# Pooled tiles reordered, transposes split by token column, and two images normalised on the scalar engine

A Trainium2 kernel in raw Bass, reviewed for correctness before it was run.

## The reference

~~~python
import numpy as np
import jax
import jax.numpy as jnp
def _softmax(x, axis=-1):
    return jax.nn.softmax(x, axis=axis)
def _gelu(x):
    return jax.nn.gelu(x, approximate=True)
def _silu(x):
    return jax.nn.silu(x)
def _sigmoid(x):
    return jax.nn.sigmoid(x)
def _layernorm(x, axis=-1, eps=1e-05):
    m = jnp.mean(x, axis=axis, keepdims=True)
    v = jnp.var(x, axis=axis, keepdims=True)
    return (x - m) / jnp.sqrt(v + eps)
def _scatter_add(tgt, idx, src, axis=0):
    return tgt.at[idx].add(src)
def _segment_sum(src, seg, n):
    return jax.ops.segment_sum(src, seg, n)
kernel_name = 'mk_conv_preact_d1_conv_nchw512_r4_39bca0'
def setup_inputs(seed: int=0):
    np.random.seed(seed)
    _w = jnp.asarray
    def _rec_inputs():
        import jax
        import jax.numpy as jnp
        _gk = jax.random.key(seed)
        x = -0.000125 + 0.9999 * jax.random.normal(jax.random.fold_in(_gk, 1), (4, 128, 32, 32), jnp.float32)
        return x
    x = _rec_inputs()
    def _L0_conv_setup():
        import jax, jax.numpy as jnp
        import numpy as np
        WS = 2
        NH = 8
        def window_attn(x, Wqkv, bqkv, scale, ws=WS, nh=NH):
            B, H, W, C = x.shape
            hg, wg = (H // ws, W // ws)
            hd = C // nh
            xw = x.reshape(B, hg, ws, wg, ws, C).transpose(0, 1, 3, 2, 4, 5)
            qkv = (xw @ Wqkv + bqkv).reshape(B, hg * wg, ws * ws, 3, nh, hd)
            q, k, v = jnp.transpose(qkv, (3, 0, 1, 4, 2, 5))
            attn = jax.nn.softmax(jnp.einsum('bgnqd,bgnkd->bgnqk', q, k) * scale, axis=-1)
            o = jnp.einsum('bgnqk,bgnkd->bgnqd', attn, v)
            o = o.transpose(0, 1, 3, 2, 4).reshape(B, hg, wg, ws, ws, C)
            return o.transpose(0, 1, 3, 2, 4, 5).reshape(B, H, W, C)
        key = jax.random.key(seed)
        k1, k2, k3, k4, k5 = jax.random.split(key, 5)
        B, C, H, W = (4, 128, 32, 32)
        x = jax.random.normal(k1, (B, C, H, W), dtype=jnp.float32)
        Wqkv = jax.random.normal(k2, (C, 3 * C), dtype=jnp.float32) * 0.02
        bqkv = jax.random.normal(k3, (3 * C,), dtype=jnp.float32) * 0.02
        Wproj = jax.random.normal(k4, (C, C), dtype=jnp.float32) * 0.02
        bproj = jax.random.normal(k5, (C,), dtype=jnp.float32) * 0.02
        return {'x': x, 'Wqkv': Wqkv, 'bqkv': bqkv, 'Wproj': Wproj, 'bproj': bproj}
    _L0_conv_all = _L0_conv_setup()
    _L0_conv_in = {k: v for k, v in _L0_conv_all.items() if k in ('Wqkv', 'bqkv', 'Wproj', 'bproj')}
    del _L0_conv_all
    return {'x': x, 'L0_conv_Wqkv': _L0_conv_in['Wqkv'], 'L0_conv_bqkv': _L0_conv_in['bqkv'], 'L0_conv_Wproj': _L0_conv_in['Wproj'], 'L0_conv_bproj': _L0_conv_in['bproj']}
def reference(x, L0_conv_Wqkv, L0_conv_bqkv, L0_conv_Wproj, L0_conv_bproj):
    import jax
    import jax.numpy as jnp
    def _L0_conv_ref(x, Wqkv, bqkv, Wproj, bproj):
        import jax, jax.numpy as jnp
        import numpy as np
        WS = 2
        NH = 8
        def window_attn(x, Wqkv, bqkv, scale, ws=WS, nh=NH):
            B, H, W, C = x.shape
            hg, wg = (H // ws, W // ws)
            hd = C // nh
            xw = x.reshape(B, hg, ws, wg, ws, C).transpose(0, 1, 3, 2, 4, 5)
            qkv = (xw @ Wqkv + bqkv).reshape(B, hg * wg, ws * ws, 3, nh, hd)
            q, k, v = jnp.transpose(qkv, (3, 0, 1, 4, 2, 5))
            attn = jax.nn.softmax(jnp.einsum('bgnqd,bgnkd->bgnqk', q, k) * scale, axis=-1)
            o = jnp.einsum('bgnqk,bgnkd->bgnqd', attn, v)
            o = o.transpose(0, 1, 3, 2, 4).reshape(B, hg, wg, ws, ws, C)
            return o.transpose(0, 1, 3, 2, 4, 5).reshape(B, H, W, C)
        B, C, H, W = x.shape
        scale = (C // NH) ** (-0.5)
        xr = x.reshape(B, H, W, C)
        g = window_attn(xr, Wqkv, bqkv, scale) @ Wproj + bproj
        l = xr.reshape(B, C, H, W)
        l = l.reshape(B, C, H // 2, 2, W // 2, 2).mean(axis=(3, 5))
        h, w = (H // 2, W // 2)
        l = l.reshape(B, h, w, C)
        l = window_attn(l, Wqkv, bqkv, scale)
        l = l.reshape(B, C, h, w)
        px = jnp.pad(l, ((0, 0), (0, 0), (1, 0), (0, 0)), mode='reflect')
        lx = 0.5 * (px[:, :, :-1, :] + px[:, :, 1:, :])
        py = jnp.pad(l, ((0, 0), (0, 0), (0, 0), (0, 1)), mode='reflect')
        ly = 0.5 * (py[..., :-1] + py[..., 1:])
        l = jax.image.resize(lx + ly, (B, C, H, W), method='bilinear')
        l = l.reshape(B, H, W, C)
        return (g + l).transpose(0, 3, 1, 2)
    def _gn(v, G=32, eps=1e-05):
        B_, C_, H_, W_ = v.shape
        g = v.reshape(B_, G, C_ // G, H_, W_)
        m = jnp.mean(g, axis=(2, 3, 4), keepdims=True)
        s = jnp.var(g, axis=(2, 3, 4), keepdims=True)
        return ((g - m) / jnp.sqrt(s + eps)).reshape(v.shape)
    def _ln_c(v, eps=1e-06):
        m = jnp.mean(v, axis=1, keepdims=True)
        s = jnp.var(v, axis=1, keepdims=True)
        return (v - m) / jnp.sqrt(s + eps)
    def _ln_t(v, eps=1e-05):
        m = jnp.mean(v, axis=-1, keepdims=True)
        s = jnp.var(v, axis=-1, keepdims=True)
        return (v - m) / jnp.sqrt(s + eps)
    def _to_tokens(v):
        B_, C_, H_, W_ = v.shape
        return v.reshape(B_, C_, H_ * W_).transpose(0, 2, 1)
    def _from_tokens(t, like):
        B_, C_, H_, W_ = like.shape
        return t.transpose(0, 2, 1).reshape(B_, C_, H_, W_)
    x = x + _L0_conv_ref(_gn(x), L0_conv_Wqkv, L0_conv_bqkv, L0_conv_Wproj, L0_conv_bproj)
    return x
_drawn_inputs = setup_inputs
def setup_inputs(seed=0):
    import zlib
    import numpy as np
    out = dict(_drawn_inputs(seed))
    spreads = {}
    factors = {'L0_conv_bproj': 2.777}
    for name, (base, spread) in spreads.items():
        noise = np.random.default_rng([zlib.crc32(name.encode()), seed]).standard_normal(out[name].shape)
        drawn = base * np.exp(spread * noise) if base else spread * noise
        out[name] = jnp.asarray(drawn.astype(out[name].dtype))
    for name, factor in factors.items():
        out[name] = (out[name] * factor).astype(out[name].dtype)
    return out
~~~

## The kernel before

This version passed the check below.

~~~python
from contextlib import ExitStack
import numpy as np
import concourse.bass as bass
from concourse import mybir
ALU = mybir.AluOpType
ACT = mybir.ActivationFunctionType
AX = mybir.AxisListType
F32 = mybir.dt.float32
BF16 = mybir.dt.bfloat16
B, C, H, W = 4, 128, 32, 32
PIX = H * W
P = 128
K = PIX // P
HEADS = 8
HD = C // HEADS
GROUP = 4
EPS = 1e-5
WIN = 4
TILE_W = 128
PAIRS = WIN * WIN
NS = PAIRS * HEADS
SCALE = HD ** -0.5
DVE_QUERIES = 3
POOL_QUERIES = WIN - DVE_QUERIES
VBUF = 3
HALVES = 2
CH = C // HALVES
TOK = CH * K
PH, PW = H // 2, W // 2
KL = PH * PW // P
TILES = [(0, 0), (0, 1), (1, 0), (None, 0), (1, 1), (None, 1), (2, 0), (2, 1), (3, 0), (3, 1)]
N = len(TILES)
POOLED = [n for n, t in enumerate(TILES) if t[0] is None]
FULL = [n for n, t in enumerate(TILES) if t[0] is not None]
STATS = [(0, 1), (1, 1), (2, 2)]
LAST = B - 1
STEPS = range(-1, N + 1)
MID = {-1: [("xt", 1, 0)], 2: [("xt", 2, 0)], 3: [("xt", 2, 1)], 4: [("xt", 3, 0)],
       5: [("xt", 3, 1)]}
LATE = {-1: [("mean", 2), ("xt", 1, 1), ("var", 2)], 0: [("lt", 0)], 2: [("lt", 1)], 4: [("out", 0, 0)], 5: [("out", 0, 1)],
        6: [("out", 1, 0)], 7: [("out", 1, 1)], 8: [("out", 2, 0)], 9: [("out", 2, 1), ("begin", LAST, 0), ("begin", LAST, 1)],
        10: [("end", LAST, 0), ("end", LAST, 1)]}
WARM = {0: 12, 2: 8}
PROLOGUE = [("mean", 0), ("var", 0), ("xt", 0, 0), ("xt", 0, 1), ("mean", 1), ("var", 1)]
JOBS = PROLOGUE + [j for s in STEPS for j in MID.get(s, []) + LATE.get(s, [])]
def jobs_of(kinds):
    return [j for j in JOBS if j[0] in kinds]
def resize_blocks():
    def blur(n, front):
        m = np.zeros((n, n))
        for i in range(n):
            other = (i - 1 if i else 1) if front else (i + 1 if i < n - 1 else n - 2)
            m[i, i] += 0.5
            m[i, other] += 0.5
        return m
    def double(n):
        m = np.zeros((2 * n, n))
        for i in range(n):
            m[2 * i, i] += 0.75
            m[2 * i, max(i - 1, 0)] += 0.25
            m[2 * i + 1, i] += 0.75
            m[2 * i + 1, min(i + 1, n - 1)] += 0.25
        return m
    up_y, up_x = double(PH), double(PW)
    r = np.kron(up_y @ blur(PH, True), up_x) + np.kron(up_y, up_x @ blur(PW, False))
    r = r.T.reshape(KL, P, K, P)
    used = [(k, l) for k in range(K) for l in range(KL) if r[l, :, k].any()]
    return used, np.stack([r[l, :, k] for k, l in used], 1).astype(np.float32)
def halved_scores(n):
    return n > 0
def halved_values(n):
    return n < N - 1
BLOCKS, RESIZE = resize_blocks()
def conv_attention_kernel(nc, x, w_qkv, b_qkv, w_proj, b_proj, resize, out):
    x_dram = x.rearrange("b c h w -> b c (h w)")
    out_dram = out.rearrange("b f h w -> b f (h w)")
    with ExitStack() as ctx:
        def sb(name, shape, dt=F32):
            return ctx.enter_context(nc.sbuf_tensor(name, shape, dt))
        def psum(name):
            return ctx.enter_context(nc.psum_tensor(name, [P, 512], F32))
        def sem(name):
            return ctx.enter_context(nc.semaphore(name))
        ident = sb("ident", [P, P])
        group_mean = sb("group_mean", [P, P])
        ones3 = sb("ones3", [3, P], BF16)
        half_pow = sb("half_pow", [P, B])
        w_sb = sb("w_sb", [P, 3 * C])
        wqk = sb("wqk", [P, 2, C])
        w_mix = sb("w_mix", [P, 3 * C])
        wqk_mix = sb("wqk_mix", [P, 2, C])
        wp_sb = sb("wp_sb", [P, C])
        resize_sb = sb("resize_sb", [P, len(BLOCKS), P])
        bias3 = sb("bias3", [3, 2 * C])
        minus = sb("minus", [3, 2])
        part = sb("part", [3, 2, 2 * C], BF16)
        rest = sb("rest", [3, 2 * C])
        bias_qk = sb("bias_qk", [3, 2 * C], BF16)
        bias_v = sb("bias_v", [P, 1])
        bias_p = sb("bias_p", [P, 1])
        x_sb = sb("x_sb", [P, B, PIX])
        xn = sb("xn", [P, B, PIX])
        bn = sb("bn", [P, B, 2, 6])
        mv = sb("mv", [P, B, 2])
        gstat = sb("gstat", [P, B, 2])
        dev = sb("dev", [P, B])
        dev2 = sb("dev2", [P, B])
        gvar = sb("gvar", [P, B])
        rstd = sb("rstd", [P, B])
        offset = sb("offset", [P, B])
        xt = sb("xt", [P, B, K * C])
        lt = sb("lt", [P, 2, 2 * KL * C])
        ot = sb("ot", [P, N, 512])
        out_sb = sb("out_sb", [P, B, PIX])
        q_sb = sb("q_sb", [P, 2, POOL_QUERIES * C])
        k_sb = sb("k_sb", [P, 2, WIN * C])
        v_sb = sb("v_sb", [P, VBUF, WIN * C])
        qk = sb("qk", [P, 2, PAIRS * C])
        pv = sb("pv", [P, 2, PAIRS * C])
        st_sb = sb("st_sb", [P, 2, TILE_W])
        row_max = sb("row_max", [P, 2, WIN * HEADS])
        shifted = sb("shifted", [P, 2, NS])
        expd = sb("expd", [P, 2, NS])
        denom = sb("denom", [P, 2, WIN * HEADS])
        inv = sb("inv", [P, 2, WIN * HEADS])
        q_ps = [psum("q_ps0"), psum("q_ps1")]
        k_ps = psum("k_ps")
        v_ps = psum("v_ps")
        sm_ps = [psum("sm_ps0"), psum("sm_ps1")]
        ot_ps = psum("ot_ps")
        job_ps = psum("job_ps")
        ST, SC, PR = slice(0, TILE_W), slice(TILE_W, TILE_W + NS), slice(2 * NS, 3 * NS)
        x0_rest = sem("x0_rest")
        x_loaded = [sem(f"x_loaded{b}") for b in range(B)]
        w_loaded, bias_loaded, bv_loaded, bp_loaded, wp_loaded, resize_loaded, mix_loaded = (
            sem("w_loaded"), sem("bias_loaded"), sem("bv_loaded"), sem("bp_loaded"), sem("wp_loaded"),
            sem("resize_loaded"), sem("mix_loaded"))
        out_stored = sem("out_stored")
        consts_set, consts_made = sem("consts_set"), sem("consts_made")
        minus_made, bias_step, bias_made = sem("minus_made"), sem("bias_step"), sem("bias_made")
        wqk_made = sem("wqk_made")
        bn_done, mv_done, dev_done, dev2_done = (
            sem("bn_done"), sem("mv_done"), sem("dev_done"), sem("dev2_done"))
        rstd_done, offset_done, xn_done = sem("rstd_done"), sem("offset_done"), sem("xn_done")
        k_made, q_made, kq_out, v_made, v_out = sem("k_made"), sem("q_made"), sem("kq_out"), sem("v_made"), sem("v_out")
        qk_dve, qk_pool, st_made, st_out, s_made = (
            sem("qk_dve"), sem("qk_pool"), sem("st_made"), sem("st_out"), sem("s_made"))
        max_done, shift_done, exp_done, denom_done, inv_done, prob_done = (
            sem("max_done"), sem("shift_done"), sem("exp_done"), sem("denom_done"), sem("inv_done"), sem("prob_done"))
        pv_dve, qk_halved, pv_halved, ot_made, ot_out = (
            sem("pv_dve"), sem("qk_halved"), sem("pv_halved"), sem("ot_made"), sem("ot_out"))
        job_made, job_act, job_dve = sem("job_made"), sem("job_act"), sem("job_dve")
        OUT_FIRST = jobs_of(("out",))[0]
        ACT_JOBS = jobs_of(("xt", "lt"))
        DVE_JOBS = jobs_of(("mean", "var", "out", "begin", "end"))
        def bank(job):
            if job in ACT_JOBS:
                return ot_ps if job == ("xt", 0, 1) else v_ps
            return k_ps if job in (("begin", LAST, 1), ("end", LAST, 1)) else job_ps
        def job_read(eng, job):
            if job in ACT_JOBS:
                eng.wait_ge(job_act, ACT_JOBS.index(job) + 1)
            else:
                eng.wait_ge(job_dve, DVE_JOBS.index(job) + 1)
        xt_view = xt[:, :, :].rearrange("f b (r s T w) -> f b r s T w", r=2, s=2, T=2)
        xt_rows = xt[:, :, :].rearrange("f b (n g m) -> f b g n m", g=2, m=8)
        ot_full = ot_ps[:, :].rearrange("f (k2 s i r c4) -> f s r i k2 c4", k2=4, s=2, i=8, r=2)
        ident_full = ident[:, :].rearrange("p (a b c) -> p a b c", a=8, b=4)
        ident_chan = ident[:, :].rearrange("p (a b c) -> p a b c", a=16, b=2)
        lt_view = lt[:, :, :].rearrange("f g (r s w) -> f g r s w", r=2, s=2)
        job_pool = v_ps[:, :].rearrange("f (r s b i j) -> f b s i r j", r=2, s=2, b=2, i=8)
        ot_pool = ot_ps[:, :].rearrange("f (b s i r j) -> f s r b i j", b=2, s=2, i=8, r=2)
        ident_pool = ident[:, :].rearrange("p (a b c) -> p a b c", a=2, b=8)
        ident_pchan = ident[:, :].rearrange("p (a b c) -> p a b c", a=8, b=2)
        def mixed(ap):
            return ap.rearrange("c (r x y z) -> c r y x z", x=PW, y=2, z=2)
        def tokens(n, r, s):
            b, half = TILES[n]
            return lt_view[:, half, r, s] if b is None else xt_view[:, b, r, s, half]
        def query_key_operands(n, query, queries, i):
            to = qk[:, n % 2, :].rearrange("w (d q k h) -> w q k d h", d=HD, q=WIN, k=WIN)[:, query]
            q = queries[:, i * C:(i + 1) * C].rearrange("w (d h) -> w d h", d=HD).unsqueeze(1)
            keys = k_sb[:, n % 2, :].rearrange("w (k d h) -> w k d h", k=WIN, d=HD)
            return to, q.broadcast_to([P, WIN, HD, HEADS]), keys
        block = ctx.enter_context(nc.Block())
        @block.sync
        def _(sp):
            for i in range(2):
                sp.dma_start(x_sb[:, 0, i * 512:(i + 1) * 512], x_dram[0, :, i * 512:(i + 1) * 512]).then_inc(
                    x_loaded[0] if i == 0 else x0_rest, 16)
            for b in range(1, B):
                sp.dma_start(x_sb[:, b, :], x_dram[b]).then_inc(x_loaded[b], 16)
            for b in range(B - 1):
                sp.wait_ge(job_dve, DVE_JOBS.index(("out", b, 1)) + 1)
                sp.dma_start(out_dram[b], out_sb[:, b, :]).then_inc(out_stored, 16)
            for t, job in enumerate((("begin", LAST, 1), ("end", LAST, 1))):
                sp.wait_ge(job_dve, DVE_JOBS.index(job) + 1)
                sp.dma_start(out_dram[LAST, :, t * TOK:(t + 1) * TOK],
                             out_sb[:, LAST, t * TOK:(t + 1) * TOK]).then_inc(out_stored, 16)
            sp.wait_ge(out_stored, 16 * (B + 1))
        @block.gpsimd
        def _(pool):
            nc.gpsimd.memset(ident[:, :], 0.0).then_inc(consts_set, 1)
            nc.gpsimd.memset(group_mean[:, :], 1.0 / GROUP).then_inc(consts_set, 1)
            nc.gpsimd.memset(half_pow[:, :], -0.5).then_inc(consts_set, 1)
            nc.gpsimd.memset(ones3[:, :], 1.0).then_inc(consts_set, 1)
            nc.gpsimd.memset(minus[:, :], -1.0).then_inc(consts_set, 1)
            pool.wait_ge(consts_set, 5)
            nc.gpsimd.affine_select(out=minus[:, :], in_=minus[:, :], compare_op=ALU.is_gt, fill=0.0, base=0,
                                    pattern=[[-1, 2]], channel_multiplier=1).then_inc(minus_made, 1)
            nc.gpsimd.affine_select(out=ident[:, :], in_=ident[:, :], compare_op=ALU.not_equal, fill=1.0, base=0,
                                    pattern=[[-1, P]], channel_multiplier=1).then_inc(consts_made, 1)
            gm = group_mean[:, :].rearrange("p (g c) -> p g c", c=GROUP)
            nc.gpsimd.affine_select(out=gm, in_=gm, compare_op=ALU.is_ge, fill=0.0, base=0,
                                    pattern=[[-GROUP, P // GROUP], [0, GROUP]],
                                    channel_multiplier=1).then_inc(consts_set, 1)
            pool.wait_ge(consts_set, 6)
            nc.gpsimd.affine_select(out=gm, in_=gm, compare_op=ALU.is_ge, fill=0.0, base=GROUP - 1,
                                    pattern=[[GROUP, P // GROUP], [0, GROUP]],
                                    channel_multiplier=-1).then_inc(consts_made, 1)
            def inverse_std(g):
                b0, nb = STATS[g]
                pool.wait_ge(job_dve, DVE_JOBS.index(("var", g)) + 1)
                nc.gpsimd.tensor_tensor(rstd[:, b0:b0 + nb], gvar[:, b0:b0 + nb], half_pow[:, b0:b0 + nb],
                                        ALU.pow).then_inc(rstd_done, 1)
                if g == 2:
                    pool.wait_ge(rstd_done, g + 1)
                    nc.gpsimd.tensor_tensor(offset[:, b0:b0 + nb], gstat[:, b0:b0 + nb, 0], rstd[:, b0:b0 + nb],
                                            ALU.mult).then_inc(offset_done, 1)
            def query_key(n):
                pool.wait_ge(kq_out, 2 * (n + 1))
                if n >= 2:
                    pool.wait_ge(st_made, n - 1)
                for i in range(POOL_QUERIES):
                    ins = nc.gpsimd.tensor_tensor(*query_key_operands(n, DVE_QUERIES + i, q_sb[:, n % 2, :], i),
                                                  ALU.mult)
                ins.then_inc(qk_pool, 1)
            def halve_scores(n):
                if not halved_scores(n):
                    return
                pool.wait_ge(qk_dve, n + 1)
                pool.wait_ge(qk_pool, n + 1)
                low, high = qk[:, n % 2, 0:HD // 2 * NS], qk[:, n % 2, HD // 2 * NS:]
                nc.gpsimd.tensor_tensor(low, low, high, ALU.add).then_inc(qk_halved, 1)
            def halve_values(n):
                if not halved_values(n):
                    return
                pool.wait_ge(pv_dve, n + 1)
                v = pv[:, n % 2, :].rearrange("w (q two kf) -> w q two kf", q=WIN, two=2)
                nc.gpsimd.tensor_tensor(v[:, :, 0], v[:, :, 0], v[:, :, 1], ALU.add).then_inc(pv_halved, 1)
            inverse_std(0)
            inverse_std(1)
            query_key(0)
            for s in range(-1, N):
                if s + 1 < N:
                    halve_scores(s + 1)
                if s + 2 < N:
                    query_key(s + 2)
                if s == 0:
                    inverse_std(2)
                if s >= 0:
                    halve_values(s)
        @block.scalar
        def _(act):
            act.dma_start(bias3[:, :], b_qkv[0:2 * C].unsqueeze(0).broadcast_to([3, 2 * C])).then_inc(bias_loaded, 16)
            rows = w_qkv.rearrange("(a y x z) n -> a y z x n", a=2, y=2, z=2)
            for a in range(2):
                for y in range(2):
                    for z in range(2):
                        at = a * P // 2 + y * 2 + z
                        act.dma_start(w_mix[at:at + P // 2 - 3:4, :], rows[a, y, z]).then_inc(mix_loaded, 16)
            act.dma_start(w_sb[:, :], w_qkv).then_inc(w_loaded, 16)
            act.dma_start(bias_v[:, :], b_qkv[2 * C:3 * C].rearrange("(p a) -> p a", a=1)).then_inc(bv_loaded, 16)
            act.dma_start(bias_p[:, :], b_proj.rearrange("(p a) -> p a", a=1)).then_inc(bp_loaded, 16)
            act.dma_start(wp_sb[:, :], w_proj).then_inc(wp_loaded, 16)
            act.dma_start(resize_sb[:, :, :], resize).then_inc(resize_loaded, 16)
            for to, w, loaded, count in ((wqk_mix, w_mix, mix_loaded, 128), (wqk, w_sb, w_loaded, 16)):
                act.wait_ge(loaded, count)
                for a in range(2):
                    nc.scalar.copy(to[:, a, :].rearrange("c (d h) -> c d h", d=HD),
                                   w[:, a * C:(a + 1) * C].rearrange("c (h d) -> c d h", h=HEADS)).then_inc(wqk_made, 1)
            def read_job(job):
                act.wait_ge(job_made, JOBS.index(job) + 1)
                if job[0] == "xt":
                    _, b, half = job
                    nc.scalar.copy(xt_rows[:, b, half], bank(job)[:, :].rearrange("f (n m) -> f n m", m=8)
                                   ).then_inc(job_act, 1)
                else:
                    nc.scalar.mul(lt[:, job[1], :], bank(job)[:, :], 0.25).then_inc(job_act, 1)
            def queries_keys_out(n):
                act.wait_ge(k_made, n + 1)
                if n >= 2:
                    act.wait_ge(qk_dve, n - 1)
                    act.wait_ge(qk_pool, n - 1)
                nc.scalar.copy(k_sb[:, n % 2, :], k_ps[:, :]).then_inc(kq_out, 1)
                act.wait_ge(q_made, n + 1)
                nc.scalar.copy(q_sb[:, n % 2, :], q_ps[n % 2][:, DVE_QUERIES * C:]).then_inc(kq_out, 1)
            def values_out(n):
                act.wait_ge(v_made, n + 1)
                if n >= VBUF:
                    act.wait_ge(pv_dve, n - VBUF + 1)
                nc.scalar.copy(v_sb[:, n % VBUF, :], v_ps[:, :]).then_inc(v_out, 1)
            def scores_t_out(n):
                act.wait_ge(st_made, n + 1)
                if n >= 2:
                    act.wait_ge(s_made, n - 1)
                nc.scalar.copy(st_sb[:, n % 2, :], sm_ps[n % 2][:, ST]).then_inc(st_out, 1)
            def exponent(n):
                act.wait_ge(shift_done, n + 1)
                if n >= 2:
                    act.wait_ge(prob_done, n - 1)
                nc.scalar.activation(expd[:, n % 2, :], shifted[:, n % 2, :], ACT.Exp, scale=SCALE).then_inc(exp_done, 1)
            def attention_out(n):
                act.wait_ge(ot_made, n + 1)
                nc.scalar.activation(ot[:, n, :], ot_ps[:, :], ACT.Identity, bias=bias_v[:, 0:1]).then_inc(ot_out, 1)
            for job in PROLOGUE:
                if job in ACT_JOBS:
                    read_job(job)
            act.wait_ge(bv_loaded, 16)
            queries_keys_out(0)
            values_out(0)
            for s in STEPS:
                if 0 <= s < N:
                    exponent(s)
                if s + 2 < N:
                    queries_keys_out(s + 2)
                if 0 <= s - 1:
                    attention_out(s - 1)
                if s + 2 < N:
                    values_out(s + 2)
                if 0 <= s + 1 < N:
                    scores_t_out(s + 1)
                for job in MID.get(s, []) + LATE.get(s, []):
                    if job in ACT_JOBS:
                        read_job(job)
        @block.vector
        def _(dve):
            def split_bias():
                dve.wait_ge(bias_loaded, 16)
                dve.wait_ge(minus_made, 1)
                nc.vector.tensor_copy(part[:, 0, :], bias3[:, :]).then_inc(bias_step, 1)
                dve.wait_ge(bias_step, 1)
                nc.vector.scalar_tensor_tensor(out=rest[:, :], in0=part[:, 0, :], scalar=minus[:, 0:1], in1=bias3[:, :],
                                               op0=ALU.mult, op1=ALU.add).then_inc(bias_step, 1)
                dve.wait_ge(bias_step, 2)
                nc.vector.tensor_copy(part[:, 1, :], rest[:, :]).then_inc(bias_step, 1)
                dve.wait_ge(bias_step, 3)
                order = "p (h d) -> p d h"
                for a in range(2):
                    at = slice(a * C, (a + 1) * C)
                    nc.vector.scalar_tensor_tensor(
                        out=bias_qk[:, at].rearrange("p (d h) -> p d h", d=HD),
                        in0=part[:, 1, at].rearrange(order, h=HEADS), scalar=minus[:, 1:2],
                        in1=rest[:, at].rearrange(order, h=HEADS), op0=ALU.mult, op1=ALU.add).then_inc(bias_made, 1)
            def batch_stats(g):
                b0, nb = STATS[g]
                for b in range(b0, b0 + nb):
                    dve.wait_ge(x_loaded[b], 16)
                    for i in range(2):
                        if b == 0 and i == 1:
                            dve.wait_ge(x0_rest, 16)
                        nc.vector.bn_stats(bn[:, b, i, :], x_sb[:, b, i * 512:(i + 1) * 512]).then_inc(bn_done, 1)
                for b in range(b0, b0 + nb):
                    dve.wait_ge(bn_done, 2 * (b + 1))
                    nc.vector.bn_aggr(mv[:, b, :], bn[:, b, :, :].rearrange("p i s -> p (i s)")).then_inc(mv_done, 1)
            def spread(g):
                b0, nb = STATS[g]
                bs = slice(b0, b0 + nb)
                dve.wait_ge(job_made, JOBS.index(("mean", g)) + 1)
                dve.wait_ge(mv_done, b0 + nb)
                m = job_ps[:, 0:2 * nb].rearrange("p (b s) -> p b s", s=2)
                nc.vector.tensor_tensor(dev[:, bs], mv[:, bs, 0], m[:, :, 0], ALU.subtract).then_inc(dev_done, 1)
                nc.vector.tensor_copy(gstat[:, bs, :], m).then_inc(job_dve, 1)
                dve.wait_ge(dev_done, g + 1)
                nc.vector.tensor_tensor(dev2[:, bs], dev[:, bs], dev[:, bs], ALU.mult).then_inc(dev2_done, 1)
            def variance(g):
                b0, nb = STATS[g]
                bs = slice(b0, b0 + nb)
                dve.wait_ge(job_made, JOBS.index(("var", g)) + 1)
                dve.wait_ge(job_dve, DVE_JOBS.index(("mean", g)) + 1)
                nc.vector.scalar_tensor_tensor(out=gvar[:, bs], in0=job_ps[:, 0:nb], scalar=EPS, in1=gstat[:, bs, 1],
                                               op0=ALU.add, op1=ALU.add).then_inc(job_dve, 1)
            def normalise(b):
                dve.wait_ge(rstd_done, 1 + min(b, 2))
                for y in range(2):
                    nc.vector.tensor_scalar(
                        mixed(xn[:, b, :])[:, :, y], x_sb[:, b, :].rearrange("c (r y x z) -> c r y x z", y=2, x=PW, z=2)[:, :, y],
                        gstat[:, b, 0:1], rstd[:, b:b + 1], ALU.subtract, ALU.mult).then_inc(xn_done, 1)
            def query_key(n):
                dve.wait_ge(kq_out, 2 * (n + 1))
                if n >= 2:
                    dve.wait_ge(st_made, n - 1)
                for i in range(DVE_QUERIES):
                    ins = nc.vector.tensor_tensor(*query_key_operands(n, i, q_ps[n % 2][:, :], i), ALU.mult)
                ins.then_inc(qk_dve, 1)
            def by_key(ap):
                return ap.rearrange("w (q k h) -> w q k h", q=WIN, k=WIN)
            def by_head(ap):
                return ap.rearrange("w (q h) -> w q h", q=WIN)
            def shift(n):
                dve.wait_ge(s_made, n + 1)
                sc = sm_ps[n % 2][:, SC]
                nc.vector.tensor_reduce(by_head(row_max[:, n % 2, :]),
                                        sc.rearrange("w (q k h) -> w q h k", q=WIN, k=WIN), AX.X,
                                        ALU.max).then_inc(max_done, 1)
                dve.wait_ge(max_done, n + 1)
                if n >= 2:
                    dve.wait_ge(exp_done, n - 1)
                nc.vector.tensor_tensor(by_key(shifted[:, n % 2, :]), by_key(sc),
                                        by_head(row_max[:, n % 2, :]).unsqueeze(2).broadcast_to([P, WIN, WIN, HEADS]),
                                        ALU.subtract).then_inc(shift_done, 1)
            def divide(n):
                dve.wait_ge(exp_done, n + 1)
                e = expd[:, n % 2, :]
                nc.vector.tensor_reduce(by_head(denom[:, n % 2, :]),
                                        e.rearrange("w (q k h) -> w q h k", q=WIN, k=WIN), AX.X,
                                        ALU.add).then_inc(denom_done, 1)
                dve.wait_ge(denom_done, n + 1)
                nc.vector.reciprocal(inv[:, n % 2, :], denom[:, n % 2, :]).then_inc(inv_done, 1)
                dve.wait_ge(inv_done, n + 1)
                nc.vector.tensor_tensor(by_key(sm_ps[n % 2][:, PR]), by_key(e),
                                        by_head(inv[:, n % 2, :]).unsqueeze(2).broadcast_to([P, WIN, WIN, HEADS]),
                                        ALU.mult).then_inc(prob_done, 1)
            def prob_value(n):
                dve.wait_ge(prob_done, n + 1)
                dve.wait_ge(v_out, n + 1)
                if n >= 2:
                    dve.wait_ge(ot_made, n - 1)
                shape = [P, WIN, WIN * HEADS, HD]
                p = sm_ps[n % 2][:, PR].rearrange("w (q kh) -> w q kh", q=WIN)
                v = v_sb[:, n % VBUF, :].rearrange("w (kh d) -> w kh d", d=HD)
                nc.vector.tensor_tensor(pv[:, n % 2, :].rearrange("w (q kh d) -> w q kh d", q=WIN, d=HD),
                                        p.unsqueeze(3).broadcast_to(shape), v.unsqueeze(1).broadcast_to(shape),
                                        ALU.mult).then_inc(pv_dve, 1)
            def result(job):
                kind, b, half = job
                cs = {"out": slice(0, C), "begin": slice(0, CH), "end": slice(CH, C)}[kind]
                ks = slice(half * K // 2, (half + 1) * K // 2)
                dve.wait_ge(job_made, JOBS.index(job) + 1)
                nc.vector.scalar_tensor_tensor(
                    out=out_sb[:, b, :].rearrange("f (c k) -> f c k", k=K)[:, cs, ks],
                    in0=bank(job)[:, :].rearrange("f (k c) -> f c k", c=C)[:, cs], scalar=bias_p[:, 0:1],
                    in1=x_sb[:, b, :].rearrange("f (c k) -> f c k", k=K)[:, cs, ks],
                    op0=ALU.add, op1=ALU.add).then_inc(job_dve, 1)
            def results(s):
                for job in LATE.get(s, []):
                    if job[0] in ("out", "begin", "end"):
                        result(job)
            for g in range(2):
                batch_stats(g)
                spread(g)
                variance(g)
                normalise(g)
                if g == 0:
                    split_bias()
            query_key(0)
            batch_stats(2)
            dve.wait_ge(bp_loaded, 16)
            for s in range(N + 1):
                if s == 0:
                    spread(2)
                if s < N:
                    shift(s)
                if s + 1 < N:
                    query_key(s + 1)
                if s == 0:
                    variance(2)
                if s == 1:
                    normalise(2)
                    normalise(3)
                results(s - 1)
                if s < N:
                    divide(s)
                    prob_value(s)
            results(N)
        @block.tensor
        def _(pe):
            def job_begins(job):
                earlier = [j for j in JOBS[:JOBS.index(job)] if bank(j) is bank(job)]
                if earlier:
                    job_read(pe, earlier[-1])
            def do_job(job, values_before=0):
                job_begins(job)
                if values_before and bank(job) is v_ps:
                    pe.wait_ge(v_out, values_before)
                kind = job[0]
                if kind == "mean":
                    b0, nb = STATS[job[1]]
                    pe.wait_ge(mv_done, b0 + nb)
                    ins = nc.tensor.matmul(job_ps[:, 0:2 * nb], group_mean[:, :],
                                           mv[:, b0:b0 + nb, :].rearrange("p b s -> p (b s)"), start=True, stop=True)
                elif kind == "var":
                    b0, nb = STATS[job[1]]
                    pe.wait_ge(dev2_done, job[1] + 1)
                    ins = nc.tensor.matmul(job_ps[:, 0:nb], group_mean[:, :], dev2[:, b0:b0 + nb], start=True,
                                           stop=True)
                elif kind == "xt":
                    _, b, half = job
                    pe.wait_ge(xn_done, 2 * (b + 1))
                    to = bank(job)[:, :].rearrange("f (r s n k2 c4) -> f k2 s n r c4", r=2, s=2, n=16, k2=2)
                    for i in range(4):
                        k = 4 * half + i
                        ins = nc.tensor.matmul(to[:, i // 2, i % 2], xn[:, b, k * P:(k + 1) * P], ident_chan,
                                               is_transpose=True, start=True, stop=True, skip_group_check=True)
                elif kind == "lt":
                    g = job[1]
                    pe.wait_ge(xn_done, 4 * (g + 1))
                    for i in range(2):
                        rows = xn[:, 2 * g + i, :].rearrange("c (k m j) -> c k j m", k=KL, j=4)
                        for k in range(KL):
                            for j in range(4):
                                ins = nc.tensor.matmul(job_pool[:, i, k], rows[:, k, j], ident_pchan, is_transpose=True,
                                                       start=(j == 0), stop=(j == 3), skip_group_check=True)
                else:
                    _, b, half = job
                    low = POOLED[b // 2]
                    tiles = [TILES.index((b, t)) for t in range(HALVES)]
                    if kind != "end":
                        blocks = [i for i, (k, _) in enumerate(BLOCKS) if k // (K // 2) == half]
                        pe.wait_ge(ot_out, low + 1)
                        for i in blocks:
                            k, l = BLOCKS[i]
                            at = (k - half * K // 2) * C
                            low_ot = ot[:, low, :].rearrange("f (b l c) -> f b l c", b=2, l=KL)[:, b % 2, l]
                            ins = nc.tensor.matmul(bank(job)[:, at:at + C], resize_sb[:, i, :], low_ot,
                                                   start=(i == blocks[0]), stop=True, skip_group_check=True)
                    for t in {"out": (0, 1), "begin": (0,), "end": (1,)}[kind]:
                        pe.wait_ge(ot_out, tiles[t] + 1)
                        ins = nc.tensor.matmul(
                            bank(job)[:, :].rearrange("f (k t c) -> f t k c", t=HALVES, c=CH)[:, t], wp_sb[:, :],
                            ot[:, tiles[t], :].rearrange("f (h k c) -> f h k c", h=2, c=CH)[:, half],
                            start=False, stop=True, skip_group_check=True)
                ins.then_inc(job_made, 1)
            def queries_keys(n, job_between=None):
                if n >= 2:
                    pe.wait_ge(qk_dve, n - 1)
                if n >= 1:
                    pe.wait_ge(kq_out, 2 * n)
                b, half = TILES[n]
                if b is None:
                    pe.wait_ge(job_act, ACT_JOBS.index(("lt", half)) + 1)
                else:
                    pe.wait_ge(job_act, ACT_JOBS.index(("xt", b, 1)) + 1)
                weights = wqk if b is None else wqk_mix
                for a, to, made in ((1, k_ps, k_made), (0, q_ps[n % 2], q_made)):
                    if a == 0 and job_between:
                        do_job(job_between)
                    nc.tensor.matmul(to[:, :].rearrange("w (q f) -> w q f", q=WIN), ones3[:, :],
                                     bias_qk[:, a * C:(a + 1) * C].unsqueeze(1).broadcast_to([3, WIN, C]),
                                     start=True, stop=True, skip_group_check=True)
                    for r in range(2):
                        for s in range(2):
                            at = (2 * r + s) * C
                            ins = nc.tensor.matmul(to[:, at:at + C], tokens(n, r, s), weights[:, a, :], start=False,
                                                   stop=True, skip_group_check=True)
                    ins.then_inc(made, 1)
            def values(n, jobs_before):
                if n >= 1:
                    pe.wait_ge(v_out, n)
                if jobs_before:
                    pe.wait_ge(job_act, jobs_before)
                for r in range(2):
                    for s in range(2):
                        at = (2 * r + s) * C
                        weights = w_sb if TILES[n][0] is None else w_mix
                        ins = nc.tensor.matmul(v_ps[:, at:at + C], tokens(n, r, s), weights[:, 2 * C:3 * C],
                                               start=True, stop=True, skip_group_check=True)
                ins.then_inc(v_made, 1)
            def sum_scores(n):
                if halved_scores(n):
                    pe.wait_ge(qk_halved, sum(map(halved_scores, range(n + 1))))
                else:
                    pe.wait_ge(qk_dve, n + 1)
                    pe.wait_ge(qk_pool, n + 1)
                terms = HD // 2 if halved_scores(n) else HD
                if n >= 2:
                    pe.wait_ge(pv_dve, n - 1)
                for d in range(terms):
                    ins = nc.tensor.matmul(sm_ps[n % 2][:, ST], qk[:, n % 2, d * NS:(d + 1) * NS], ident[:, :], is_transpose=True,
                                           start=(d == 0), stop=(d == terms - 1))
                ins.then_inc(st_made, 1)
            def turn_scores(n):
                pe.wait_ge(st_out, n + 1)
                nc.tensor.transpose(sm_ps[n % 2][:, SC], st_sb[:, n % 2, :], ident[:, :]).then_inc(s_made, 1)
            def sum_values(n):
                if halved_values(n):
                    pe.wait_ge(pv_halved, sum(map(halved_values, range(n + 1))))
                else:
                    pe.wait_ge(pv_dve, n + 1)
                terms = WIN // 2 if halved_values(n) else WIN
                if n >= 1:
                    pe.wait_ge(ot_out, n)
                dst, eye = (ot_pool, ident_pool) if TILES[n][0] is None else (ot_full, ident_full)
                pv_n = pv[:, n % 2, :].rearrange("w (q k f) -> w q k f", q=WIN, k=WIN)
                for r in range(2):
                    for s in range(2):
                        for k in range(terms):
                            ins = nc.tensor.matmul(dst[:, s, r], pv_n[:, 2 * r + s, k], eye, is_transpose=True,
                                                   start=(k == 0), stop=(k == terms - 1), skip_group_check=True)
                ins.then_inc(ot_made, 1)
            def keep_warm(n):
                for _ in range(n):
                    nc.tensor.transpose(sm_ps[1][:, ST], ident[:, :], ident[:, :])
            pe.wait_ge(consts_made, 2)
            for n, job in enumerate(PROLOGUE[:4]):
                if n in WARM:
                    keep_warm(WARM[n])
                do_job(job)
            pe.wait_ge(wqk_made, 2)
            pe.wait_ge(bias_made, 2)
            keep_warm(4)
            queries_keys(0, PROLOGUE[4])
            do_job(PROLOGUE[5])
            pe.wait_ge(mix_loaded, 128)
            values(0, 0)
            turned = 2
            for s in STEPS:
                if s + 2 < N:
                    queries_keys(s + 2)
                if 0 <= s - 1:
                    sum_values(s - 1)
                if s + 2 < N:
                    values(s + 2, turned)
                if 0 <= s + 1 < N:
                    sum_scores(s + 1)
                for job in MID.get(s, []):
                    do_job(job, min(s + 3, N))
                if 0 <= s + 1 < N:
                    turn_scores(s + 1)
                for job in LATE.get(s, []):
                    if job == OUT_FIRST:
                        pe.wait_ge(wp_loaded, 16)
                        pe.wait_ge(resize_loaded, 16)
                    do_job(job, min(s + 3, N))
                turned += sum(job in ACT_JOBS for job in MID.get(s, []) + LATE.get(s, []))
def kernel(**inputs):
    import concourse.bacc as bacc
    from concourse.bass_utils import run_bass_kernel_spmd
    nc = bacc.Bacc("TRN2", target_bir_lowering=False, num_devices=1)
    names = ["x", "L0_conv_Wqkv", "L0_conv_bqkv", "L0_conv_Wproj", "L0_conv_bproj"]
    arrays = {f"in_{name}": np.ascontiguousarray(inputs[name]) for name in names}
    arrays["in_resize"] = RESIZE
    args = [nc.dram_tensor(name, a.shape, F32, kind="ExternalInput").ap() for name, a in arrays.items()]
    args.append(nc.dram_tensor("out_0", (B, C, H, W), F32, kind="ExternalOutput").ap())
    conv_attention_kernel(nc, *args)
    r = run_bass_kernel_spmd(nc, [arrays], core_ids=[0])
    return r.results[0]["out_0"]
~~~

## The change

The change takes load off the vector engine by normalising images 2 and 3 on the scalar engine as `x * rstd + offset`, with `offset` built from a negated group mean. It moves the pooled tiles to positions 2 and 7 and re-places the transpose, pooling and output jobs, so that outputs can begin earlier. Each `xt` job now produces one column parity `s` of the tokens, so the key matmuls of one side can start before the other side is copied. The PE warm-up counts are retuned as well.

~~~diff
--- before.py
+++ after.py
@@ -27,23 +27,24 @@
 CH = C // HALVES
 TOK = CH * K
 PH, PW = H // 2, W // 2
 KL = PH * PW // P
-TILES = [(0, 0), (0, 1), (1, 0), (None, 0), (1, 1), (None, 1), (2, 0), (2, 1), (3, 0), (3, 1)]
+TILES = [(0, 0), (0, 1), (None, 0), (1, 0), (1, 1), (2, 0), (2, 1), (None, 1), (3, 0), (3, 1)]
 N = len(TILES)
 POOLED = [n for n, t in enumerate(TILES) if t[0] is None]
 FULL = [n for n, t in enumerate(TILES) if t[0] is not None]
 STATS = [(0, 1), (1, 1), (2, 2)]
 LAST = B - 1
 STEPS = range(-1, N + 1)
-MID = {-1: [("xt", 1, 0)], 2: [("xt", 2, 0)], 3: [("xt", 2, 1)], 4: [("xt", 3, 0)],
-       5: [("xt", 3, 1)]}
-LATE = {-1: [("mean", 2), ("xt", 1, 1), ("var", 2)], 0: [("lt", 0)], 2: [("lt", 1)], 4: [("out", 0, 0)], 5: [("out", 0, 1)],
-        6: [("out", 1, 0)], 7: [("out", 1, 1)], 8: [("out", 2, 0)], 9: [("out", 2, 1), ("begin", LAST, 0), ("begin", LAST, 1)],
+MID = {-1: [("lt", 0), ("xt", 1, 0)], 2: [("xt", 2, 0), ("xt", 2, 1)], 3: [("xt", 3, 0)], 4: [("lt", 1)], 5: [("xt", 3, 1)]}
+LATE = {-1: [("mean", 2), ("var", 2)], 0: [("xt", 1, 1)],
+        3: [("out", 0, 0)], 4: [("out", 0, 1)], 5: [("out", 1, 0)], 6: [("out", 1, 1)],
+        8: [("out", 2, 0)], 9: [("out", 2, 1), ("begin", LAST, 0), ("begin", LAST, 1)],
         10: [("end", LAST, 0), ("end", LAST, 1)]}
-WARM = {0: 12, 2: 8}
+WARM = (12, 2, 8, 0, 4)
 PROLOGUE = [("mean", 0), ("var", 0), ("xt", 0, 0), ("xt", 0, 1), ("mean", 1), ("var", 1)]
 JOBS = PROLOGUE + [j for s in STEPS for j in MID.get(s, []) + LATE.get(s, [])]
+NORMAL_STEP = {1: [2], 2: [3]}
 def jobs_of(kinds):
     return [j for j in JOBS if j[0] in kinds]
 def resize_blocks():
     def blur(n, front):
@@ -65,8 +66,10 @@
     r = np.kron(up_y @ blur(PH, True), up_x) + np.kron(up_y, up_x @ blur(PW, False))
     r = r.T.reshape(KL, P, K, P)
     used = [(k, l) for k in range(K) for l in range(KL) if r[l, :, k].any()]
     return used, np.stack([r[l, :, k] for k, l in used], 1).astype(np.float32)
+def step_of(job):
+    return next(s for s in STEPS if job in MID.get(s, []) + LATE.get(s, []))
 def halved_scores(n):
     return n > 0
 def halved_values(n):
     return n < N - 1
@@ -106,8 +109,9 @@
         dev = sb("dev", [P, B])
         dev2 = sb("dev2", [P, B])
         gvar = sb("gvar", [P, B])
         rstd = sb("rstd", [P, B])
+        neg_mean = sb("neg_mean", [P, B])
         offset = sb("offset", [P, B])
         xt = sb("xt", [P, B, K * C])
         lt = sb("lt", [P, 2, 2 * KL * C])
         ot = sb("ot", [P, N, 512])
@@ -140,9 +144,10 @@
         minus_made, bias_step, bias_made = sem("minus_made"), sem("bias_step"), sem("bias_made")
         wqk_made = sem("wqk_made")
         bn_done, mv_done, dev_done, dev2_done = (
             sem("bn_done"), sem("mv_done"), sem("dev_done"), sem("dev2_done"))
-        rstd_done, offset_done, xn_done = sem("rstd_done"), sem("offset_done"), sem("xn_done")
+        rstd_done, neg_done, offset_done = sem("rstd_done"), sem("neg_done"), sem("offset_done")
+        xn_dve, xn_act = sem("xn_dve"), sem("xn_act")
         k_made, q_made, kq_out, v_made, v_out = sem("k_made"), sem("q_made"), sem("kq_out"), sem("v_made"), sem("v_out")
         qk_dve, qk_pool, st_made, st_out, s_made = (
             sem("qk_dve"), sem("qk_pool"), sem("st_made"), sem("st_out"), sem("s_made"))
         max_done, shift_done, exp_done, denom_done, inv_done, prob_done = (
@@ -162,19 +167,21 @@
                 eng.wait_ge(job_act, ACT_JOBS.index(job) + 1)
             else:
                 eng.wait_ge(job_dve, DVE_JOBS.index(job) + 1)
         xt_view = xt[:, :, :].rearrange("f b (r s T w) -> f b r s T w", r=2, s=2, T=2)
-        xt_rows = xt[:, :, :].rearrange("f b (n g m) -> f b g n m", g=2, m=8)
+        xt_side = xt[:, :, :].rearrange("f b (r s m) -> f b s r m", r=2, s=2)
         ot_full = ot_ps[:, :].rearrange("f (k2 s i r c4) -> f s r i k2 c4", k2=4, s=2, i=8, r=2)
         ident_full = ident[:, :].rearrange("p (a b c) -> p a b c", a=8, b=4)
         ident_chan = ident[:, :].rearrange("p (a b c) -> p a b c", a=16, b=2)
         lt_view = lt[:, :, :].rearrange("f g (r s w) -> f g r s w", r=2, s=2)
         job_pool = v_ps[:, :].rearrange("f (r s b i j) -> f b s i r j", r=2, s=2, b=2, i=8)
         ot_pool = ot_ps[:, :].rearrange("f (b s i r j) -> f s r b i j", b=2, s=2, i=8, r=2)
         ident_pool = ident[:, :].rearrange("p (a b c) -> p a b c", a=2, b=8)
         ident_pchan = ident[:, :].rearrange("p (a b c) -> p a b c", a=8, b=2)
-        def mixed(ap):
-            return ap.rearrange("c (r x y z) -> c r y x z", x=PW, y=2, z=2)
+        def plain(t, b, y):
+            return t[:, b, :].rearrange("c (r y x z) -> c y r x z", y=2, x=PW, z=2)[:, y]
+        def mixed(t, b, y):
+            return t[:, b, :].rearrange("c (r x y z) -> c y r x z", x=PW, y=2, z=2)[:, y]
         def tokens(n, r, s):
             b, half = TILES[n]
             return lt_view[:, half, r, s] if b is None else xt_view[:, b, r, s, half]
         def query_key_operands(n, query, queries, i):
@@ -220,13 +227,15 @@
                                     channel_multiplier=-1).then_inc(consts_made, 1)
             def inverse_std(g):
                 b0, nb = STATS[g]
                 pool.wait_ge(job_dve, DVE_JOBS.index(("var", g)) + 1)
+                if g == 2:
+                    pool.wait_ge(neg_done, 1)
                 nc.gpsimd.tensor_tensor(rstd[:, b0:b0 + nb], gvar[:, b0:b0 + nb], half_pow[:, b0:b0 + nb],
                                         ALU.pow).then_inc(rstd_done, 1)
                 if g == 2:
                     pool.wait_ge(rstd_done, g + 1)
-                    nc.gpsimd.tensor_tensor(offset[:, b0:b0 + nb], gstat[:, b0:b0 + nb, 0], rstd[:, b0:b0 + nb],
+                    nc.gpsimd.tensor_tensor(offset[:, b0:b0 + nb], neg_mean[:, b0:b0 + nb], rstd[:, b0:b0 + nb],
                                             ALU.mult).then_inc(offset_done, 1)
             def query_key(n):
                 pool.wait_ge(kq_out, 2 * (n + 1))
                 if n >= 2:
@@ -281,13 +290,19 @@
                                    w[:, a * C:(a + 1) * C].rearrange("c (h d) -> c d h", h=HEADS)).then_inc(wqk_made, 1)
             def read_job(job):
                 act.wait_ge(job_made, JOBS.index(job) + 1)
                 if job[0] == "xt":
-                    _, b, half = job
-                    nc.scalar.copy(xt_rows[:, b, half], bank(job)[:, :].rearrange("f (n m) -> f n m", m=8)
+                    _, b, side = job
+                    nc.scalar.copy(xt_side[:, b, side], bank(job)[:, :].rearrange("f (r m) -> f r m", r=2)
                                    ).then_inc(job_act, 1)
                 else:
                     nc.scalar.mul(lt[:, job[1], :], bank(job)[:, :], 0.25).then_inc(job_act, 1)
+            def normalise(b):
+                act.wait_ge(rstd_done, 3)
+                act.wait_ge(offset_done, 1)
+                for y in range(2):
+                    nc.scalar.activation(mixed(xn, b, y), plain(x_sb, b, y), ACT.Identity, bias=offset[:, b:b + 1],
+                                         scale=rstd[:, b:b + 1]).then_inc(xn_act, 1)
             def queries_keys_out(n):
                 act.wait_ge(k_made, n + 1)
                 if n >= 2:
                     act.wait_ge(qk_dve, n - 1)
@@ -321,8 +336,10 @@
             values_out(0)
             for s in STEPS:
                 if 0 <= s < N:
                     exponent(s)
+                for b in NORMAL_STEP.get(s, []):
+                    normalise(b)
                 if s + 2 < N:
                     queries_keys_out(s + 2)
                 if 0 <= s - 1:
                     attention_out(s - 1)
@@ -369,8 +386,10 @@
                 dve.wait_ge(job_made, JOBS.index(("mean", g)) + 1)
                 dve.wait_ge(mv_done, b0 + nb)
                 m = job_ps[:, 0:2 * nb].rearrange("p (b s) -> p b s", s=2)
                 nc.vector.tensor_tensor(dev[:, bs], mv[:, bs, 0], m[:, :, 0], ALU.subtract).then_inc(dev_done, 1)
+                if g == 2:
+                    nc.vector.tensor_scalar(neg_mean[:, bs], m[:, :, 0], -1.0, None, ALU.mult).then_inc(neg_done, 1)
                 nc.vector.tensor_copy(gstat[:, bs, :], m).then_inc(job_dve, 1)
                 dve.wait_ge(dev_done, g + 1)
                 nc.vector.tensor_tensor(dev2[:, bs], dev[:, bs], dev[:, bs], ALU.mult).then_inc(dev2_done, 1)
             def variance(g):
@@ -382,11 +401,10 @@
                                                op0=ALU.add, op1=ALU.add).then_inc(job_dve, 1)
             def normalise(b):
                 dve.wait_ge(rstd_done, 1 + min(b, 2))
                 for y in range(2):
-                    nc.vector.tensor_scalar(
-                        mixed(xn[:, b, :])[:, :, y], x_sb[:, b, :].rearrange("c (r y x z) -> c r y x z", y=2, x=PW, z=2)[:, :, y],
-                        gstat[:, b, 0:1], rstd[:, b:b + 1], ALU.subtract, ALU.mult).then_inc(xn_done, 1)
+                    nc.vector.tensor_scalar(mixed(xn, b, y), plain(x_sb, b, y), gstat[:, b, 0:1], rstd[:, b:b + 1],
+                                            ALU.subtract, ALU.mult).then_inc(xn_dve, 1)
             def query_key(n):
                 dve.wait_ge(kq_out, 2 * (n + 1))
                 if n >= 2:
                     dve.wait_ge(st_made, n - 1)
@@ -464,11 +482,8 @@
                 if s + 1 < N:
                     query_key(s + 1)
                 if s == 0:
                     variance(2)
-                if s == 1:
-                    normalise(2)
-                    normalise(3)
                 results(s - 1)
                 if s < N:
                     divide(s)
                     prob_value(s)
@@ -494,18 +509,21 @@
                     pe.wait_ge(dev2_done, job[1] + 1)
                     ins = nc.tensor.matmul(job_ps[:, 0:nb], group_mean[:, :], dev2[:, b0:b0 + nb], start=True,
                                            stop=True)
                 elif kind == "xt":
-                    _, b, half = job
-                    pe.wait_ge(xn_done, 2 * (b + 1))
-                    to = bank(job)[:, :].rearrange("f (r s n k2 c4) -> f k2 s n r c4", r=2, s=2, n=16, k2=2)
+                    _, b, side = job
+                    if b < 2:
+                        pe.wait_ge(xn_dve, 2 * (b + 1))
+                    else:
+                        pe.wait_ge(xn_act, 2 * (b - 1))
+                    to = bank(job)[:, :].rearrange("f (r n k2 c4) -> f k2 n r c4", r=2, n=16, k2=4)
                     for i in range(4):
-                        k = 4 * half + i
-                        ins = nc.tensor.matmul(to[:, i // 2, i % 2], xn[:, b, k * P:(k + 1) * P], ident_chan,
+                        k = 2 * i + side
+                        ins = nc.tensor.matmul(to[:, i], xn[:, b, k * P:(k + 1) * P], ident_chan,
                                                is_transpose=True, start=True, stop=True, skip_group_check=True)
                 elif kind == "lt":
                     g = job[1]
-                    pe.wait_ge(xn_done, 4 * (g + 1))
+                    pe.wait_ge(xn_act if g else xn_dve, 4)
                     for i in range(2):
                         rows = xn[:, 2 * g + i, :].rearrange("c (k m j) -> c k j m", k=KL, j=4)
                         for k in range(KL):
                             for j in range(4):
@@ -538,19 +556,19 @@
                     pe.wait_ge(kq_out, 2 * n)
                 b, half = TILES[n]
                 if b is None:
                     pe.wait_ge(job_act, ACT_JOBS.index(("lt", half)) + 1)
-                else:
-                    pe.wait_ge(job_act, ACT_JOBS.index(("xt", b, 1)) + 1)
                 weights = wqk if b is None else wqk_mix
                 for a, to, made in ((1, k_ps, k_made), (0, q_ps[n % 2], q_made)):
                     if a == 0 and job_between:
                         do_job(job_between)
                     nc.tensor.matmul(to[:, :].rearrange("w (q f) -> w q f", q=WIN), ones3[:, :],
                                      bias_qk[:, a * C:(a + 1) * C].unsqueeze(1).broadcast_to([3, WIN, C]),
                                      start=True, stop=True, skip_group_check=True)
-                    for r in range(2):
-                        for s in range(2):
+                    for s in range(2):
+                        if b is not None and a == 1:
+                            pe.wait_ge(job_act, ACT_JOBS.index(("xt", b, s)) + 1)
+                        for r in range(2):
                             at = (2 * r + s) * C
                             ins = nc.tensor.matmul(to[:, at:at + C], tokens(n, r, s), weights[:, a, :], start=False,
                                                    stop=True, skip_group_check=True)
                     ins.then_inc(made, 1)
@@ -602,14 +620,13 @@
                 for _ in range(n):
                     nc.tensor.transpose(sm_ps[1][:, ST], ident[:, :], ident[:, :])
             pe.wait_ge(consts_made, 2)
             for n, job in enumerate(PROLOGUE[:4]):
-                if n in WARM:
-                    keep_warm(WARM[n])
+                keep_warm(WARM[n])
                 do_job(job)
             pe.wait_ge(wqk_made, 2)
             pe.wait_ge(bias_made, 2)
-            keep_warm(4)
+            keep_warm(WARM[4])
             queries_keys(0, PROLOGUE[4])
             do_job(PROLOGUE[5])
             pe.wait_ge(mix_loaded, 128)
             values(0, 0)
~~~

## The check

The check is the build for the chip, then a run in the instruction-level simulator with its race detector on. The run must end, and the outputs must be finite and agree with the reference within bounds. The ways it can end:

A. it passes
B. a data race: two accesses to the same memory (SBUF, PSUM or DRAM) that nothing orders, a PSUM bank conflict among them
C. a semaphore race: a wait that different increments can meet, or an increment or clear that is not ordered with a wait and can change what the wait sees
D. deadlock or hang: instructions wait on each other for ever, whether the build finds the cycle, the simulator stops, or the run times out
E. NaN or inf turns up in an output or on the way
F. wrong values: finite, but they differ from the reference by more than the check allows
G. a read of memory that was never written or still holds another tile's data, or an access out of bounds
H. the build refuses the kernel: no space, an operand or instruction that the hardware rules do not allow, or a check of the builder such as low-precision accumulation
I. the chip stops the program with an error

## The review, before the run

**Token layout.** The old path put block k at xt column `r*512 + (k%2)*256 + n*16 + (k//2)*4 + c4`. The new job takes `k = 2 * i + side`, writes bank column `r*256 + n*16 + i*4 + c4`, and `xt_side` copies it to `r*512 + side*256 + n*16 + i*4 + c4`. These are the same position. The four transposes cover 2·16·4·4 = 512 columns, so the ACT copy reads no unwritten PSUM. `tokens(n, r, s)` then needs only job `("xt", b, s)`, which matches the new wait inside the `s` loop. The query pass and `values(n)` follow on PE in program order.

**Job order.** JOBS is mean0, var0, xt00, xt01, mean1, var1, lt0, xt10, mean2, var2, xt11, xt20, xt21, xt30, out00, lt1, out01, xt31, and then the remaining outputs. PE issues and ACT reads in that order.
- Tile 2 (step 0) needs lt0 from step -1.
- Tile 3 (step 1) needs xt10 and xt11 from steps -1 and 0.
- Tile 5 (step 3) needs xt20 and xt21 from step 2.
- Tile 7 (step 5) needs lt1 from step 4.
- Tile 8 (step 6) needs xt30 and xt31 from steps 3 and 5.

Each comes from an earlier step.

**v_ps reuse.** Two jobs now sit back to back in MID at steps -1 and 2. The second waits for the first through `job_begins` (xt10: `job_act >= 3`; xt21: `job_act >= 6`). Both also wait `v_out >= s + 3`. `turned` runs 2, 4, 5, 5, 7, 8, 9, 10, so each `values` waits for every earlier job's copy. On ACT, `values_out(s+2)` and `scores_t_out(s+1)` come before the job reads. On PE, `sum_scores` comes before MID and `turn_scores` after it. No cycle appears.

**Normalisation on ACT.** This is the place that deserves the least trust.
- `xn_act` counts 2 after image 2 and 4 after image 3. The waits are `2 * (b - 1)`, giving 2 and 4, and lt1 waits 4. lt0 waits `xn_dve >= 4`, which images 0 and 1 supply.
- ACT step 1 waits for `inverse_std(2)`. Pool runs that after `query_key(2)`, which needs only ACT step 0 (`kq_out >= 6`), and after `variance(2)` in DVE step 0. There is no loop.
- ACT never waits on `x_loaded[2]` or `x_loaded[3]`. The order is transitive: DVE waits for the load before `bn_stats`, and the chain runs through `mv_done`, the PE jobs, `job_dve` and Pool to `rstd_done >= 3`.
- Sign: `offset = neg_mean * rstd`, and Identity gives `x*rstd - mean*rstd`, as required. Bias and scale are both [P, 1] fp32 operands, which the Trainium skill's "ScalarE: Activation LUTs" allows.
- `plain` and `mixed` both give [P, 16, 16, 2].

**neg_mean.** DVE reads job_ps before the `gstat` copy that increments `job_dve`. PE's var2 waits for `job_dve >= 5`, so the in-order DVE protects the bank from overwrite. Pool waits `neg_done` before use. The [P, 2] shapes agree.

**Outputs.** out00 at step 3 needs `ot_out >= 3`; `attention_out(2)` runs in ACT step 3 before the ACT job reads. out10 at step 5 needs 5, which `attention_out(4)` supplies. out20 at step 8 needs 8. `begin` at step 9 needs 9. DVE consumes each LATE list one step later, in DVE_JOBS order, and `job_begins` waits for the previous job_ps read.

**Weights for the earlier pooled tile.** Tile 2 reads `wqk` and `w_sb`. ACT waits `w_loaded` and makes `wqk` before any `job_act` increment, so `job_act >= 3` covers both.

**Also safe.** The warm-up transposes touch only `sm_ps[1]` before its first use. The s/r swap leaves the column ranges disjoint after a single clearing bias matmul. `neg_mean` adds 16 bytes per partition. Tile parity is handled generically, and pooled lookups use `POOLED` and `TILES.index`. The fused affine differs from subtract-then-multiply only by rounding.

Remaining doubts are `tensor_scalar` with `None` as its second scalar, and the three-dimensional ACT patterns; both look legal.

Chances: A 93%, B 2%, C 0.5%, D 1.5%, E 0.5%, F 1%, G 0.5%, H 1%, I 0%.
Forecast: A.

## The result

The version passed the check.

## Why

The run ended with correct outputs and no race report. That settles the version as a whole for this check. Nothing shown isolates a single line, so each slip named below is not run.

**ACT normalisation against Pool.** In ACT step 1, `normalise(2)` stands before `queries_keys_out(3)` and waits for `rstd_done` 3 and `offset_done` 1. In Pool's stream, `query_key(2)` stands before `inverse_std(2)` and waits `kq_out >= 6`. ACT supplies that count in step 0, through `queries_keys_out(2)`, so this wait closes no loop with ACT's step 1.

With image 2 under step 0 of `NORMAL_STEP`, ACT would wait at `normalise(2)` before issuing `queries_keys_out(2)`. Pool would wait at `query_key(2)` for that copy, ahead of the `inverse_std(2)` ACT needs. That is a deadlock (not run).

**The moved pooled tile.** Tile 2 is now `(None, 0)`, and PE starts `queries_keys(2)` in step 0 with a wait for `job_act` 3. The job list holds `("lt", 0)` in step -1, third among the ACT jobs, so the count comes from an earlier step. Had the job stayed in LATE of step 0, PE would wait at the top of step 0 for a job it issues later in that step (not run). Tile 7 has the same shape: lt1 is the ninth ACT job, placed in step 4, and is needed in step 5.

**The bank v_ps.** Two jobs now follow each other in MID at steps -1 and 2. `job_begins` makes the second wait for ACT's copy of the first: xt10 waits for 3, xt21 for 6. `pe.wait_ge(v_out, values_before)` protects the value tile, and `turned` makes the next `values` wait for all earlier copies.

**Column layout.** The block `k = 2 * i + side` lands at `r*512 + side*256 + n*16 + i*4 + c4`. With `k%2 = side` and `k//2 = i`, this is the position the old code used. Keeping the old `k = 4 * half + i` with the new view would have put blocks at wrong columns, with finite wrong tokens (not run). One `side` now fills exactly the tokens of one `s`, so the wait for `("xt", b, s)` inside the key loop suffices. The query pass and `values` follow in PE order.

**Counts.** `xn_dve` ends at 4 and `xn_act` at 4, each with one writer. PE waits 2 and 4 on each for the xt jobs, and 4 for either lt job.

**Sign.** ACT computes `scale * in + bias`, so the bias must be `-mean * rstd`. `neg_mean` provides that, and Pool waits `neg_done` before reading it. The old product, which no engine read, used `gstat`, the positive mean, and as this bias would have added the mean instead of removing it; whether the bounds would catch an error of that size is not shown.

**job_ps under neg_mean.** PE's var2 never waits on `neg_done`. The `gstat` copy issued after `neg_mean` raises `job_dve` to 5, and var2 waits for that, so the order rests on DVE working in sequence. The detector accepted this.

The evidence does not settle how much slack the placements have, nor whether the change is faster.

## On a chip

The read of `job_ps` by `neg_mean` is kept from PE's next write only by DVE order: the `gstat` copy and the `dev2` product, whose increments var2 waits for, come after it; the Trainium skill's "TensorE: Matmul & The Clock Gate" describes the VectorE queue as strict FIFO, which supports the order of issue, but no chip run is shown. The warm-up counts and the gain from moving work to ACT depend on timing, which this pass does not measure.

## The review in hindsight

The forecast was right. The deciding step was tracing the move to ACT through Pool: `inverse_std(2)` runs "after `query_key(2)`, which needs only ACT step 0 (`kq_out >= 6`)", while ACT waits in step 1. That one-step gap rules out a loop through that wait. The quoted "only" is too strong: `query_key(2)` also waits `st_made` 1, which PE supplies in step -1.

The second deciding step was writing out JOBS in order and checking that each tile's job lies in an earlier step. The third was working the column index through both layouts instead of trusting the new names.

One real gap remains. The review closed on "both look legal" for `tensor_scalar` with `None` as second scalar and for the ACT patterns with three free dimensions. No printed line supported the `None`, and the ACT patterns had only the fact that DVE ran the same ones in the version before; the run closed both.

## What to carry to other kernels

When work moves to another engine, place its new waits in that engine's program order and check that no producer in the chain needs something the same engine issues later. When tiles or jobs are reordered, write the whole job list out and check that every tile's job is issued earlier in the stream that waits for it. When a transpose is split along another axis, compute the destination index of a general element, in symbols, under both layouts. When subtract-then-multiply becomes scale and bias, check the sign of the bias at its source.
